# Multi-head attention, group normalisation and single-head attention over sixteen images

A Trainium2 kernel in raw Bass, and a series of changes to it. Each change is traced through the code, then its result is given.

The program for each engine runs a prologue, a looped body pass and a last pass over sixteen images, and each pass is a list of slots that name an attention tile, a filler projection, a statistics step and staging tasks. TensorE forms scores and projections in the two `ring` buffers and sums attention values in `acc`, while ScalarE and VectorE do the softmax and the evacuation, sharing the normalisation with GpSimd. Most matmul operands are held as a rounded high part, written by ScalarE, and a low part, written by VectorE or GpSimd by subtraction, and in `by_channel` and `by_token` three of the four cross products are summed. `x_stage` and `o_f` are reused in turn for loaded images, value stages, attention outputs and the two channel halves `h0` and `h1` of the normalised tensor. Explicit semaphores, most of whose awaited counts are computed from the slot lists, order the handovers between engines.

## The inputs

The reference program's inputs, by name, type and shape:

~~~text
x: float32 [16, 256, 32, 32]
L0_conv_Wp: float32 [768, 256]
L0_conv_bp: float32 [768]
L0_conv_Wo: float32 [256, 256]
L0_conv_bo: float32 [256]
L1_conv_norm_w: float32 [256]
L1_conv_norm_b: float32 [256]
L1_conv_qkv_w: float32 [768, 256]
L1_conv_proj_w: float32 [256, 256]
L1_conv_proj_b: float32 [256]
~~~

## The kernel

This version passes the check below. Parts that the changes do not touch are left out, as marked.

~~~python
import numpy as np
import concourse.bass as bass
import concourse.mybir as mybir
from contextlib import ExitStack
F32 = mybir.dt.float32
F32R = mybir.dt.float32r
ALU = mybir.AluOpType
ACT = mybir.ActivationFunctionType
AX = mybir.AxisListType
P = 128
B, C, HW = 16, 256, 32 * 32
HEADS, D = 4, 64
CC = C // P
JT = HW // P
HALF = 512
IT = HALF // P
GROUPS = 8
GSIZE = C // GROUPS
EPS = 1e-5
Q_SCALE = D ** -0.5
L1_SCALE = C ** -0.5
LEAD = 6
LAG = 2
POOL_NORM = (0, 1, 2)
PRO, BODY, LAST = "prologue", "body", "last"
LOOPS = B - 1
def heads(*hs):
    return [("H", h, c) for h in hs for c in range(2)]
L1_UNITS = [("L", 0, 1), ("L", 0, 0)]
REST_UNITS = [("H", 2, 1)] + heads(3)
NEXT_TILES = [(REST_UNITS[i // IT], i % IT) for i in range(LEAD)]
def tiles_of(units, gen):
    return [(u, it, gen) for u in units for it in range(IT)]
def make_slots(kind):
    first_units = heads(0, 1) + [("H", 2, 0)]
    if kind == PRO:
        lead_in, units, gap = 12 + LEAD, first_units, None
        fill = {0: "w0", 1: "w1", 2: "w2", 3: "w3", 4: "w4", 5: "w5",
                6: "K0", 7: "Q0", 8: "Va", 9: "Vb", 10: "Q1", 11: "K1"}
        stat = {}
        do = {2: ["x0"], 4: ["x1"], 13: ["VS"], 20: ["y0"], 24: ["y1"]}
    elif kind == BODY:
        lead_in, units, gap = 0, REST_UNITS + first_units + L1_UNITS, None
        fill = {0: "K0", 2: "Q0", 7: "Q1", 8: "Va", 10: "Vb", 12: "K1", 15: "W0", 16: "W1",
                23: "g0", 24: "g1", 28: "va", 30: "vb"}
        stat = {18: "G1", 19: "G2"}
        do = {0: ["O0"], 10: ["O1a"], 13: ["O1b"], 14: ["VS"], 16: ["s0"], 17: ["s1"],
              20: ["h0"], 21: ["h1"], 34: ["y0"], 37: ["y1"]}
    else:
        lead_in, units, gap = 0, REST_UNITS + L1_UNITS, (12, 14)
        fill = {14: "W0", 15: "W1", 18: "g0", 19: "g1", 20: "va", 22: "vb"}
        stat = {16: "G1", 17: "G2"}
        do = {0: ["O0"], 10: ["O1a"], 13: ["O1b"], 14: ["s0"], 15: ["s1"], 17: ["h0", "h1"]}
    real = tiles_of(units, 0)
    order = [None] * lead_in + real
    if gap:
        order = order[:gap[0]] + [None] * gap[1] + order[gap[0]:]
    following = [] if kind == LAST else [(u, it, 1) for u, it in NEXT_TILES]
    slots = []
    for s, t in enumerate(order):
        a = s + LEAD
        ahead = order[a] if a < len(order) else (following[a - len(order)] if a - len(order) < len(following) else None)
        slots.append(dict(tile=t, score=ahead, fill=fill.get(s), stat=stat.get(s),
                          do=do.get(s, [])))
    return slots
SLOTS = {k: make_slots(k) for k in (PRO, BODY, LAST)}
def value_slots(slots, s):
    out = [s - LAG] if s >= LAG and slots[s - LAG]["tile"] else []
    if s == len(slots) - 1:
        out += [k for k in range(s - LAG + 1, s + 1) if slots[k]["tile"]]
    return out
def finished(slots, s):
    return [slots[k]["tile"][0] for k in value_slots(slots, s) if slots[k]["tile"][1] == IT - 1]
def ring_order(kind):
    out = []
    for sl in SLOTS[kind]:
        out += [sl["fill"]] if sl["fill"] else []
        out += [sl["score"]] if sl["score"] else []
    return out
def softmax_tile(kind, s):
    if s == 0:
        return None if kind == PRO else (*NEXT_TILES[-1], 0)
    return SLOTS[kind][s - 1]["score"]
def norm_tile(kind, s):
    if s == 0:
        return None if kind == PRO else (*NEXT_TILES[-2], 0)
    return softmax_tile(kind, s - 1)
def softmax_order(kind):
    return [t for t in (softmax_tile(kind, s) for s in range(len(SLOTS[kind]))) if t]
def norm_order(kind):
    return [t for t in (norm_tile(kind, s) for s in range(len(SLOTS[kind]))) if t]
def per_slot(kind, of):
    return [x for s in range(len(SLOTS[kind])) for x in of(SLOTS[kind], s)]
def jts(slots, k):
    u, it, _ = slots[k]["tile"]
    return [(u, 2 * it), (u, 2 * it + 1)]
def order_of(pick):
    return {k: pick(k) for k in (PRO, BODY, LAST)}
def done_fills(kind, skip=()):
    return [sl["fill"] for sl in SLOTS[kind] if sl["fill"] and sl["fill"] not in skip]
def tasks(kind, names):
    return [d for sl in SLOTS[kind] for d in sl["do"] if d in names]
NEXT_X = ("y0", "y1")
NO_HI = ("W0", "W1")
ORDER = {
# ... lines 106 to 129 left out
    def __init__(self, kind, n):
        self.kind, self.n = kind, n
    def base(self, name):
        o = ORDER[name]
        if self.kind == PRO:
            return 0
        if self.kind == BODY:
            return self.n * len(o[BODY]) + len(o[PRO])
        return LOOPS * len(o[BODY]) + len(o[PRO]) - len([k for k in o[BODY] if k in NEXT_X])
    def back(self, name, key):
        before = [BODY] if self.kind == LAST else [PRO, BODY]
        found = {len(ORDER[name][k]) - ORDER[name][k].index(key) - 1 for k in before}
        assert len(found) == 1, (name, key, found)
        return found.pop()
    def of(self, name, key, previous=False):
        if previous:
            return self.base(name) - self.back(name, key)
        return self.base(name) + ORDER[name][self.kind].index(key) + 1
    def of_tile(self, name, tile):
        if tile in ORDER[name][self.kind]:
            return self.of(name, tile)
        return self.of(name, (tile[0], tile[1], 1), previous=True)
    def ring_buffer(self, key):
        first = 0 if self.kind == PRO else len(ORDER["ring_full"][PRO])
        return (first + ORDER["ring_full"][self.kind].index(key)) % 2
def build_program(nc, x, Wp, bp, Wo, bo, norm_w, norm_b, qkv_w, proj_w, proj_b, out):
# ... lines 156 to 158 left out
    with ctx:
        def sb(name, shape, dt=F32):
            return ctx.enter_context(nc.sbuf_tensor(name, shape, dt))
        def sem(name):
            return ctx.enter_context(nc.semaphore(name))
# ... lines 164 to 202 left out
        rstd = sb("rstd", [P, CC])
        ga = sb("ga", [P, CC])
        gam = sb("gam", [P, CC])
        gb = sb("gb", [P, CC])
        raw_wp = probs[:, 0:2, :].rearrange("p a (b c) -> p (a b) c", c=C)
        raw_wo = probs[:, 2, 0:2 * C].rearrange("p (a c) -> p a c", c=C)
# ... lines 209 to 211 left out
        ring = [ctx.enter_context(nc.psum_tensor(f"ring{i}", [P, HW], F32)) for i in range(2)]
        tbank = [ctx.enter_context(nc.psum_tensor(f"tbank{i}", [P, HALF], F32)) for i in range(2)]
        acc = [ctx.enter_context(nc.psum_tensor(f"acc{i}", [P, HALF], F32)) for i in range(2)]
        S = {name: sem(name) for name in ORDER}
        ring_full, t_full, pv_done = S["ring_full"], S["t_full"], S["pv_done"]
        max_done, exp_done, rden_done = S["max_done"], S["exp_done"], S["rden_done"]
        norm_act, norm_pool = S["norm_act"], S["norm_pool"]
        hi_done, lo_done, acc_lower, acc_done = S["hi_done"], S["lo_done"], S["acc_lower"], S["acc_done"]
        split_hi, split_lo, v3_lo, h_done = S["split_hi"], S["split_lo"], S["v3_lo"], S["h_done"]
        stat_full, stat_taken = S["stat_full"], S["stat_taken"]
        stats_done, dev_done, rstd_done = S["stats_done"], S["dev_done"], S["rstd_done"]
        thi_done, tlo_done = sem("thi_done"), sem("tlo_done")
        chain = sem("chain")
        x_loaded, resid_loaded = sem("x_loaded"), sem("resid_loaded")
        k_dup = [sem("k_dup0"), sem("k_dup1")]
        q_moved = [sem("q_moved0"), sem("q_moved1")]
        stored = sem("stored")
        w_loaded, vec_loaded, const_made, bias_scaled = sem("w_loaded"), sem("vec_loaded"), sem("const_made"), sem("bias_scaled")
        K_COPIES, Q_COPIES = 6, 3
        CHAIN = 5
        block = ctx.enter_context(nc.Block())
        def buf(unit, it):
            return unit[2] * IT + it
        def final_pass(kind, n):
            return kind == BODY and isinstance(n, int)
        def stage_tasks(sl, kind, n):
            return [d for d in sl["do"] if not (final_pass(kind, n) and d in NEXT_X)]
        def attention_part(name):
            half = "ab".find(name[2:]) if name[2:] else None
            return int(name[1]), slice(0, HW) if half is None else slice(half * HALF, (half + 1) * HALF)
        def image_passes(kind, n):
            return 0 if kind == PRO else n if kind == BODY else LOOPS
        def x_loads(kind, n, name):
            image = 0 if name[0] == "x" else 1 if kind == PRO else n + 2
            return 16 * (2 * image + int(name[1]) + 1)
        def projections(kind, n):
            return 1 if kind == PRO else n + 2
        def sp_part(sp, kind, n):
            at = At(kind, n)
            def load_x(image, cc):
                sp.dma_start(x_stage[:, :], x_t[image, cc]).then_inc(x_loaded, 16)
            low, high = slice(0, D), slice(D, 2 * D)
            def copy(dst, src, done):
                sp.dma_start(dst, src).then_inc(done, 16)
            def duplicate_k(pair):
                sp.wait_ge(lo_done, at.of("lo_done", f"K{pair}"))
                even, odd, done = 2 * pair, 2 * pair + 1, projections(kind, n) * K_COPIES * 16
                for k in (k_hh, k_ll):
                    for half in (low, high):
                        copy(k[half, odd, :].bitcast(F32), k[high, even, :].bitcast(F32), k_dup[pair])
                sp.wait_ge(k_dup[pair], done - 2 * 16)
                for k in (k_hh, k_ll):
                    copy(k[high, even, :].bitcast(F32), k[low, even, :].bitcast(F32), k_dup[pair])
            def stack_q(pair):
                sp.wait_ge(lo_done, at.of("lo_done", f"Q{pair}"))
                even, odd, done = 2 * pair, 2 * pair + 1, projections(kind, n) * Q_COPIES * 16
                copy(q_st[low, odd, :].bitcast(F32), q_st[high, even, :].bitcast(F32), q_moved[pair])
                copy(q_st[high, odd, :].bitcast(F32), o_f[high, 0, :], q_moved[pair])
                sp.wait_ge(q_moved[pair], done - 16)
                copy(q_st[high, even, :].bitcast(F32), o_f[low, 0, :], q_moved[pair])
            def load_residual(image):
                sp.wait_ge(stored, (image * 4 + 1) * 16)
                for cc in range(CC):
                    sp.dma_start(resid[:, cc, :], x_t[image, cc]).then_inc(resid_loaded, 16)
            if kind == PRO:
                sp.sem_inc(stored, 16)
# ... lines 278 to 291 left out
                for i, v in enumerate((bo, norm_w, norm_b, proj_b)):
                    sp.dma_start(vecs[:, i, :], v.rearrange("(a p) -> p a", p=P),
                                 allow_slow_non_contiguous=True).then_inc(vec_loaded, 16)
                sp.wait_ge(split_lo, at.of("split_lo", "x0"))
                load_x(0, 1)
            if kind == LAST:
# ... lines 298 to 305 left out
            if kind != LAST and not final_pass(kind, n):
# ... lines 307 to 309 left out
                else:
                    sp.wait_ge(split_lo, at.of("split_lo", "h1"))
                load_x(image, 0)
                sp.wait_ge(split_lo, at.of("split_lo", "y0"))
                load_x(image, 1)
            if kind != PRO:
                image = n if kind == BODY else B - 1
                for u in L1_UNITS:
                    sp.wait_ge(acc_done, at.of("acc_done", u))
                    cols = slice(u[2] * HALF, u[2] * HALF + HALF)
                    for cc in range(CC):
                        sp.dma_start(out_t[image, cc, :, cols], resid[:, cc, cols]).then_inc(stored, 16)
            if kind == LAST:
                sp.wait_ge(stored, (B * 4 + 1) * 16)
        def pe_part(pe, kind, n):
# ... lines 325 to 327 left out
            def products(dst, terms, start=True, stop=True):
                for i, (lhs, rhs) in enumerate(terms):
                    last = nc.tensor.matmul(dst, lhs, rhs, start=start and i == 0,
                                            stop=stop and i == len(terms) - 1)
                return last
# ... lines 333 to 369 left out
            def by_channel(dst, w_hi, w_lo, a_h, a_l):
                for j in range(2):
                    cols = slice(j * HALF, (j + 1) * HALF)
                    last = products(dst[:, cols], [
                        (l[cc], r[:, cc, cols]) for cc in range(CC)
                        for l, r in ((w_hi, a_h), (w_hi, a_l), (w_lo, a_h))])
                return last
            def by_token(dst, half, w_hi, w_lo):
                for t in range(JT // 2):
                    tok = slice((half * JT // 2 + t) * P, (half * JT // 2 + t + 1) * P)
                    last = products(dst[:, t * C:(t + 1) * C], [
                        (l[:, cc, tok], r[cc]) for cc in range(CC)
                        for l, r in ((chan_hi, w_hi), (chan_hi, w_lo), (chan_lo, w_hi))])
                return last
            def filler(name):
# ... lines 385 to 407 left out
                elif name[0] in "QK":
                    t, pair = "QK".index(name[0]), int(name[1])
                    if kind == PRO:
                        pe.wait_ge(split_hi, at.of("split_hi", "x1"))
                        pe.wait_ge(split_lo, at.of("split_lo", "x1"))
                    elif name == "K0":
                        pe.wait_ge(split_hi, at.base("split_hi"))
                        pe.wait_ge(split_lo, at.base("split_lo"))
                    cols = slice(pair * P, (pair + 1) * P)
                    last = by_channel(dst, [wp_hi[:, cc, t, cols] for cc in range(CC)],
# ... lines 418 to 421 left out
                elif name[0] == "W":
                    pe.wait_ge(split_hi, at.of("split_hi", "O1b"))
                    pe.wait_ge(split_lo, at.of("split_lo", "O1b"))
                    cols = slice(int(name[1]) * P, (int(name[1]) + 1) * P)
                    last = by_channel(dst, [wo_hi[:, cc, cols] for cc in range(CC)],
                                      [wo_lo[:, cc, cols] for cc in range(CC)], og_hi, og_lo)
                elif name[0] == "g":
                    pe.wait_ge(split_hi, at.of("split_hi", "h1"))
                    pe.wait_ge(split_lo, at.of("split_lo", "h1"))
                    cols = slice(int(name[1]) * P, (int(name[1]) + 1) * P)
                    last = by_channel(dst, [a_hi[:, cc, cols] for cc in range(CC)],
# ... lines 433 to 436 left out
                last.then_inc(ring_full, 1)
            def stat(name):
                if name == "G1":
                    pe.wait_ge(stats_done, at.of("stats_done", "s1"))
                    pe.wait_ge(acc_done, at.of("acc_done", ("H", 0, 0) if kind == BODY else ("H", 3, 1)))
                    moving = mv[:, :, 0]
                else:
                    pe.wait_ge(dev_done, at.of("dev_done", "dev"))
                    moving = spread[:, :]
                products(acc[0][:, 0:CC], [(gmean[:, :], moving)]).then_inc(stat_full, 1)
# ... lines 447 to 459 left out
            def values(s):
                order = ORDER["acc_done"][kind]
                for u, jt in jts(slots, s):
                    i = ORDER["t_full"][kind].index((u, jt))
                    first, final = jt == 0, jt == JT - 1
                    if first:
# ... lines 466 to 472 left out
                        if u == ("H", 0, 0):
                            pe.wait_ge(lo_done, at.of("lo_done", "Vb"))
                        if u == ("H", 1, 0) and kind == BODY or u == L1_UNITS[0] and kind == LAST:
                            pe.wait_ge(stat_taken, at.of("stat_taken", "G2"))
                        if u == ("H", 3, 0):
                            pe.wait_ge(v3_lo, at.base("v3_lo"))
# ... lines 479 to 514 left out
        def act_part(act, kind, n):
            at = At(kind, n)
            slots = SLOTS[kind]
            def upper(dst, src, **kw):
                return nc.scalar.activation(dst, src, ACT.Identity, **kw)
            def exponent(tile):
                u, it, _ = tile
                act.wait_ge(max_done, at.of("max_done", tile))
                free_probs(act, at, tile)
                b = buf(u, it)
                nc.scalar.activation(probs[:, b, :], ring[ring_of(at, tile)][:, :], ACT.Exp, bias=negmax[:, b:b + 1],
                                     accum_out=den[:, b:b + 1]).then_inc(exp_done, 1)
            def normalise(tile):
                b = buf(*tile[:2])
                act.wait_ge(rden_done, at.of("rden_done", tile))
                nc.scalar.activation(probs[:, b, :], probs[:, b, :], ACT.Copy,
                                     scale=rden[:, b:b + 1]).then_inc(norm_act, 1)
            def fill_hi(name):
# ... lines 533 to 546 left out
                elif name[0] in "QK":
# ... lines 548 to 552 left out
                    else:
                        if pair == 0:
                            act.wait_ge(ring_full, at.base("ring_full") - ring_back(at, (("H", 1, 1), IT - 1, 0)))
                        else:
                            act.wait_ge(ring_full, at.of("ring_full", (("H", 3, 1), IT - 1, 0)))
                        copied, copies = ((q_moved, Q_COPIES), (k_dup, K_COPIES))[t]
                        act.wait_ge(copied[pair], (projections(kind, n) - 1) * copies * 16)
                    last = upper(dst[:, 2 * pair, :], src[:, :], bias=bias0[:, t, pair:pair + 1])
                elif name[0] == "V":
                    half = "ab".index(name[1])
# ... lines 563 to 566 left out
                    for h in range(HEADS - 1):
                        upper(v_st[:, h, jt, 0:D], view[:, :, h, :])
                    stage = x_stage[:, 0:JT * D].rearrange("p (j d) -> p j d", d=D)
                    if name == "Va":
                        act.wait_ge(split_lo, at.of("split_lo", "x1") if kind == PRO else at.base("split_lo"))
                    last = nc.scalar.activation(stage[:, jt, :], view[:, :, HEADS - 1, :], ACT.Identity)
                elif name[0] == "g":
                    last = upper(og_hi[:, int(name[1]), :], src[:, :])
                else:
                    half = "ab".index(name[1])
                    last = upper(v1_hi[:, half * JT // 2:(half + 1) * JT // 2, :],
                                 src[:, :].rearrange("p (j c) -> p j c", c=C))
                last.then_inc(hi_done, 1)
            def task(name):
                if name[0] in "xy":
                    cc = int(name[1])
                    if name == "y0":
                        act.wait_ge(ring_full, at.of("ring_full", "K1" if kind == PRO else
                                                     (L1_UNITS[1], IT - 1, 0)))
                    act.wait_ge(x_loaded, x_loads(kind, n, name))
                    upper(chan_hi[:, cc, :], x_stage[:, :]).then_inc(split_hi, 1)
                elif name == "VS":
                    if kind == BODY:
                        act.wait_ge(pv_done, at.of("pv_done", (("H", 3, 1), JT - 1)))
                    act.wait_ge(hi_done, at.of("hi_done", "Vb"))
                    upper(v_st[:, HEADS - 1, :, 0:D],
                          x_stage[:, 0:JT * D].rearrange("p (j d) -> p j d", d=D)).then_inc(split_hi, 1)
                elif name[0] == "O":
                    if name == "O0":
                        act.wait_ge(acc_done, at.base("acc_done") - acc_back(at, ("H", 1, 1)))
                        act.wait_ge(ring_full, at.base("ring_full"))
                    else:
                        act.wait_ge(acc_done, at.of("acc_done", ("H", 3, "ab".index(name[2]))))
                    pair, cols = attention_part(name)
                    upper(og_hi[:, pair, cols], o_f[:, pair, cols]).then_inc(split_hi, 1)
                elif name in ("h0", "h1"):
                    cc = int(name[1])
                    act.wait_ge(h_done, at.of("h_done", name))
                    if kind == BODY and cc == 0:
                        act.wait_ge(ring_full, at.of("ring_full", "K1"))
                    upper(chan_hi[:, cc, :], (x_stage[:, :], o_f[:, 1, :])[cc]).then_inc(split_hi, 1)
            def take_lower(u):
                layer, h, c = u
                if layer == "L":
                    return
                act.wait_ge(pv_done, at.of("pv_done", (u, JT - 1)))
                if h == 0 and c == 0:
                    act.wait_ge(q_moved[1], projections(kind, n) * Q_COPIES * 16)
                if h == 2 and c == 0 and kind == BODY:
                    act.wait_ge(split_lo, at.of("split_lo", "h1"))
                nc.scalar.activation(o_f[D * (h % 2):D * (h % 2) + D, h // 2, c * HALF:(c + 1) * HALF],
                                     acc[c][D:2 * D, :], ACT.Identity).then_inc(acc_lower, 1)
            if kind == PRO:
                act.wait_ge(vec_loaded, 10 * 16)
                nc.scalar.activation(bias0[:, 0, :], bias0[:, 0, :], ACT.Copy, scale=Q_SCALE).then_inc(bias_scaled, 1)
            for s, sl in enumerate(slots):
                done = finished(slots, s)
                last_slot = s == len(slots) - 1
                for u in [] if last_slot else done:
                    take_lower(u)
                if sl["tile"]:
                    for u, jt in jts(slots, s):
                        i = ORDER["t_full"][kind].index((u, jt))
                        act.wait_ge(t_full, at.base("t_full") + i + 1)
                        if i >= 4 or kind != PRO:
                            act.wait_ge(pv_done, at.base("t_full") + i + 1 - 4)
                        upper(pt_hi[:, jt % 4, :], tbank[jt % 2][:, :]).then_inc(thi_done, 1)
                for u in done if last_slot else []:
                    take_lower(u)
                tile = norm_tile(kind, s)
                if tile and tile[1] not in POOL_NORM:
                    normalise(tile)
                tile = softmax_tile(kind, s)
                if tile:
                    exponent(tile)
                if sl["fill"] and sl["fill"] not in NO_HI:
                    fill_hi(sl["fill"])
                for name in stage_tasks(sl, kind, n):
                    task(name)
        def dve_part(dve, kind, n):
# ... lines 647 to 649 left out
            def link(instruction):
                links[0] += 1
                instruction.then_inc(chain, 1)
                dve.wait_ge(chain, image_passes(kind, n) * CHAIN + links[0])
            def lower(dst, src, hi, scale=None, bias=None):
                if scale is None and bias is None:
                    return nc.vector.tensor_tensor(dst, src, hi.bitcast(F32), ALU.subtract)
                if bias is None:
                    return nc.vector.scalar_tensor_tensor(dst, src, scale, hi.bitcast(F32), ALU.mult, ALU.subtract)
                return nc.vector.scalar_tensor_tensor(dst, src, bias, hi.bitcast(F32), ALU.add, ALU.subtract)
            def fill_lo(name):
                src = ring[at.ring_buffer(name)]
                if name in NO_HI:
                    dve.wait_ge(ring_full, at.of("ring_full", name))
                else:
                    dve.wait_ge(hi_done, at.of("hi_done", name))
                if name in ("w0", "w1"):
                    cc = int(name[1])
# ... lines 668 to 679 left out
                elif name[0] == "Q":
                    pair = int(name[1])
                    if pair == 1:
                        dve.wait_ge(q_moved[0], projections(kind, n) * Q_COPIES * 16)
                    elif kind == BODY:
                        dve.wait_ge(split_lo, at.of("split_lo", "O0"))
                    last = lower(o_f[:, 0, :], src[:, :], q_st[:, 2 * pair, :], bias=bias0[:, 0, pair:pair + 1])
                elif name[0] == "K":
                    pair = int(name[1])
                    last = lower(k_ll[:, 2 * pair, :], src[:, :], k_hh[:, 2 * pair, :], bias=bias0[:, 1, pair:pair + 1])
                elif name[0] == "V":
                    half = "ab".index(name[1])
# ... lines 692 to 695 left out
                elif name[0] == "W":
                    m = int(name[1])
                    dve.wait_ge(resid_loaded, (image_passes(kind, n) + 1) * CC * 16)
                    last = nc.vector.scalar_tensor_tensor(resid[:, m, :], src[:, :], vecs[:, 0, m:m + 1],
                                                          resid[:, m, :], ALU.add, ALU.add)
                elif name[0] == "g":
                    last = lower(og_lo[:, int(name[1]), :], src[:, :], og_hi[:, int(name[1]), :])
# ... lines 703 to 707 left out
            def take_stat(name):
                src = acc[0]
                dve.wait_ge(stat_full, at.of("stat_full", name))
                if name == "G2":
                    nc.vector.tensor_scalar(varp[:, :], src[:, 0:CC], EPS, None, ALU.add).then_inc(stat_taken, 1)
                    return
                nc.vector.tensor_copy(gm[:, :], src[:, 0:CC]).then_inc(stat_taken, 1)
                dve.wait_ge(stat_taken, at.of("stat_taken", "G1"))
                link(nc.vector.tensor_tensor(dev[:, :], mv[:, :, 0], gm[:, :], ALU.subtract))
                link(nc.vector.tensor_tensor(dev2[:, :], dev[:, :], dev[:, :], ALU.mult))
                nc.vector.tensor_tensor(spread[:, :], dev2[:, :], mv[:, :, 1], ALU.add).then_inc(dev_done, 1)
            def task(name):
                if name == "VS":
                    dve.wait_ge(split_hi, at.of("split_hi", "VS"))
                    stage = x_stage[:, 0:JT * D].rearrange("p (j d) -> p j d", d=D)
                    lower(v_st[:, HEADS - 1, :, D:2 * D], stage, v_st[:, HEADS - 1, :, 0:D]).then_inc(v3_lo, 1)
                elif name in ("s0", "s1"):
                    m = int(name[1])
                    dve.wait_ge(lo_done, at.of("lo_done", f"W{m}"))
                    nc.vector.bn_stats(bst[:, m, 0, :], resid[:, m, 0:HALF])
                    nc.vector.bn_stats(bst[:, m, 1, :], resid[:, m, HALF:HW])
                    dve.drain()
                    nc.vector.bn_aggr(mv[:, m, :], bst[:, m, :, :].rearrange("p a b -> p (a b)")).then_inc(stats_done, 1)
                elif name in ("h0", "h1"):
                    cc = int(name[1])
                    if cc == 0:
                        dve.wait_ge(rstd_done, at.of("rstd_done", "rstd"))
                        link(nc.vector.tensor_tensor(ga[:, :], rstd[:, :], vecs[:, 1, :], ALU.mult))
                        link(nc.vector.tensor_tensor(gam[:, :], gm[:, :], ga[:, :], ALU.mult))
                        link(nc.vector.tensor_tensor(gb[:, :], vecs[:, 2, :], gam[:, :], ALU.subtract))
                    nc.vector.tensor_scalar((x_stage[:, :], o_f[:, 1, :])[cc], resid[:, cc, :], ga[:, cc:cc + 1], gb[:, cc:cc + 1],
                                            ALU.mult, ALU.add).then_inc(h_done, 1)
            def take_result(u):
                layer, h, c = u
                cols = slice(c * HALF, (c + 1) * HALF)
                if layer == "H":
                    dve.wait_ge(acc_lower, at.of("acc_lower", u))
                    rows = slice(D * (h % 2), D * (h % 2) + D)
                    o = o_f[rows, h // 2, cols]
                    nc.vector.scalar_tensor_tensor(o, acc[c][0:D, :], bias0[rows, 2, h // 2:h // 2 + 1], o,
                                                   ALU.add, ALU.add).then_inc(acc_done, 1)
                else:
                    dve.wait_ge(pv_done, at.of("pv_done", (u, JT - 1)))
                    for m in range(CC):
                        last = nc.vector.scalar_tensor_tensor(resid[:, m, cols], acc[m][:, :], vecs[:, 3, m:m + 1],
                                                              resid[:, m, cols], ALU.add, ALU.add)
                    last.then_inc(acc_done, 1)
            if kind == PRO:
                dve.wait_ge(vec_loaded, 10 * 16)
            for s, sl in enumerate(slots):
                tile = softmax_tile(kind, s)
                if tile:
                    b = buf(*tile[:2])
                    dve.wait_ge(ring_full, ring_value(at, tile))
                    nc.vector.tensor_reduce(negmax[:, b:b + 1], ring[ring_of(at, tile)][:, :], axis=AX.X, op=ALU.max,
                                            negate=True).then_inc(max_done, 1)
                tile = norm_tile(kind, s)
                if tile:
                    b = buf(*tile[:2])
                    dve.wait_ge(exp_done, at.of_tile("exp_done", tile))
                    nc.vector.reciprocal(rden[:, b:b + 1], den[:, b:b + 1]).then_inc(rden_done, 1)
                done = finished(slots, s)
                urgent = s + 1 < len(slots) and any(
# ... lines 771 to 773 left out
                if sl["tile"]:
                    for u, jt in jts(slots, s):
                        i = ORDER["t_full"][kind].index((u, jt))
                        dve.wait_ge(thi_done, at.base("t_full") + i + 1)
                        lower(pt_lo[:, jt % 4, :], tbank[jt % 2][:, :], pt_hi[:, jt % 4, :]).then_inc(tlo_done, 1)
                for u in [] if urgent else done:
                    take_result(u)
                if sl["stat"]:
                    take_stat(sl["stat"])
                if sl["fill"]:
                    fill_lo(sl["fill"])
                for name in stage_tasks(sl, kind, n):
                    task(name)
        def pool_part(pool, kind, n):
            at = At(kind, n)
            slots = SLOTS[kind]
            if kind == PRO:
                pool.memset(ident[:, :], 0.0).then_inc(const_made, 1)
                pool.memset(gmean[:, :], 1.0 / GSIZE).then_inc(const_made, 1)
                pool.wait_ge(const_made, 2)
                pool.affine_select(out=ident[:, :], in_=ident[:, :], compare_op=ALU.not_equal, fill=1.0, base=0,
                                   pattern=[[-1, P]], channel_multiplier=1).then_inc(const_made, 1)
                g = gmean[:, :].rearrange("p (g c) -> p g c", c=GSIZE)
                pool.affine_select(out=g, in_=g, compare_op=ALU.is_ge, fill=0.0, base=0,
                                   pattern=[[-GSIZE, P // GSIZE], [0, GSIZE]], channel_multiplier=1).then_inc(const_made, 1)
                pool.wait_ge(const_made, 4)
                pool.affine_select(out=g, in_=g, compare_op=ALU.is_ge, fill=0.0, base=GSIZE - 1,
                                   pattern=[[GSIZE, P // GSIZE], [0, GSIZE]], channel_multiplier=-1).then_inc(const_made, 1)
            for s, sl in enumerate(slots):
                tile = norm_tile(kind, s)
                if tile and tile[1] in POOL_NORM:
                    b = buf(*tile[:2])
                    pool.wait_ge(rden_done, at.of("rden_done", tile))
                    pool.tensor_tensor(probs[:, b, :], probs[:, b, :], rden[:, b:b + 1].to_broadcast([P, HW]), ALU.mult).then_inc(norm_pool, 1)
                if sl["stat"] == "G2":
                    pool.wait_ge(stat_taken, at.of("stat_taken", "G2"))
                    pool.tensor_tensor(rstd[:, :], varp[:, :], mhalf[:, :], ALU.pow).then_inc(rstd_done, 1)
                for name in stage_tasks(sl, kind, n):
                    if name[0] in "xyOh":
                        if name[0] == "O":
                            cc, cols = attention_part(name)
                            hi, lo, src = og_hi, og_lo, o_f[:, cc, cols]
                        else:
                            cc, cols = int(name[1]), slice(0, HW)
                            hi, lo, src = chan_hi, chan_lo, o_f[:, 1, :] if name == "h1" else x_stage[:, :]
                        pool.wait_ge(split_hi, at.of("split_hi", name))
                        pool.tensor_tensor(lo[:, cc, cols], src, hi[:, cc, cols].bitcast(F32),
                                           ALU.subtract).then_inc(split_lo, 1)
        def ring_back(at, key):
            before = [BODY] if at.kind == LAST else [PRO, BODY]
            found = {len(ORDER["ring_full"][k]) - ORDER["ring_full"][k].index(key) - 1
                     for k in before if key in ORDER["ring_full"][k]}
            return min(found)
        def acc_back(at, unit):
            before = [BODY] if at.kind == LAST else [PRO, BODY]
            return min(len(ORDER["acc_done"][k]) - ORDER["acc_done"][k].index(unit) - 1 for k in before)
        def ring_value(at, tile):
            if tile in ORDER["ring_full"][at.kind]:
                return at.of("ring_full", tile)
            return at.of("ring_full", (tile[0], tile[1], 1), previous=True)
        def ring_of(at, tile):
            if tile in ORDER["ring_full"][at.kind]:
                return at.ring_buffer(tile)
            first = 0 if at.kind == PRO else len(ORDER["ring_full"][PRO])
            return (first - 1 - at.back("ring_full", (tile[0], tile[1], 1))) % 2
        def free_probs(act, at, tile):
# ... lines 840 to 852 left out
        def whole(engine, part):
            part(engine, PRO, 0)
            with engine.Fori(0, LOOPS - 1) as n:
                part(engine, BODY, n)
            part(engine, BODY, LOOPS - 1)
            part(engine, LAST, B - 1)
        @block.sync
        def _(sp):
            whole(sp, sp_part)
        @block.gpsimd
        def _(pool):
            whole(pool, pool_part)
        @block.scalar
        def _(act):
            whole(act, act_part)
        @block.vector
        def _(dve):
            whole(dve, dve_part)
        @block.tensor
        def _(pe):
            whole(pe, pe_part)
_INS = ['x', 'L0_conv_Wp', 'L0_conv_bp', 'L0_conv_Wo', 'L0_conv_bo', 'L1_conv_norm_w', 'L1_conv_norm_b',
        'L1_conv_qkv_w', 'L1_conv_proj_w', 'L1_conv_proj_b']
_OUTS = [((B, C, 32, 32), 'float32')]
def kernel(**inputs):
# ... lines 878 to 883 left out
    for name in _INS:
        a = _np.ascontiguousarray(inputs[name])
        arrays[f"in_{name}_dram"] = a
        args.append(nc.dram_tensor(f"in_{name}_dram", a.shape, _mybir.dt.from_np(a.dtype), kind="ExternalInput").ap())
    for i, (shape, dtype) in enumerate(_OUTS):
        dt = _mybir.dt.from_np(_np.dtype(dtype))
        args.append(nc.dram_tensor(f"out_{i}_dram", shape, dt, kind="ExternalOutput").ap())
# ... lines 891 to 895 left out
~~~

## The check

Each version is built for the chip and then run in the instruction-level simulator with its race detector on. The run must end, and the outputs must be finite and agree with the reference within bounds. A version can fail by a data race (a PSUM bank conflict among them), a semaphore race, a deadlock, NaN or inf, wrong values, a read of memory that it has not written, or a refusal by the build. The simulator fills memory that was never written with NaN and refuses most reads of bytes that still belong to an earlier tile.

## Change 1, to the kernel above

~~~diff
--- before.py
+++ after.py
@@ -41,11 +41,11 @@
         do = {2: ["x0"], 4: ["x1"], 13: ["VS"], 20: ["y0"], 24: ["y1"]}
     elif kind == BODY:
         lead_in, units, gap = 0, REST_UNITS + first_units + L1_UNITS, None
-        fill = {0: "K0", 2: "Q0", 7: "Q1", 8: "Va", 10: "Vb", 12: "K1", 15: "W0", 16: "W1",
+        fill = {0: "K0", 2: "Q0", 7: "Q1", 8: "Va", 10: "Vb", 12: "K1", 15: "W0", 17: "W1",
                 23: "g0", 24: "g1", 28: "va", 30: "vb"}
-        stat = {18: "G1", 19: "G2"}
-        do = {0: ["O0"], 10: ["O1a"], 13: ["O1b"], 14: ["VS"], 16: ["s0"], 17: ["s1"],
-              20: ["h0"], 21: ["h1"], 34: ["y0"], 37: ["y1"]}
+        stat = {19: "G1", 20: "G2"}
+        do = {0: ["O0"], 10: ["O1a"], 13: ["O1b"], 14: ["VS"], 16: ["s0"], 18: ["s1"],
+              21: ["h0"], 22: ["h1"], 34: ["y0"], 37: ["y1"]}
     else:
         lead_in, units, gap = 0, REST_UNITS + L1_UNITS, (12, 14)
         fill = {14: "W0", 15: "W1", 18: "g0", 19: "g1", 20: "va", 22: "vb"}
@@ -604,7 +604,7 @@
                     act.wait_ge(h_done, at.of("h_done", name))
                     if kind == BODY and cc == 0:
                         act.wait_ge(ring_full, at.of("ring_full", "K1"))
-                    upper(chan_hi[:, cc, :], (x_stage[:, :], o_f[:, 1, :])[cc]).then_inc(split_hi, 1)
+                    upper(chan_hi[:, cc, :], x_stage[:, :]).then_inc(split_hi, 1)
             def take_lower(u):
                 layer, h, c = u
                 if layer == "L":
@@ -613,7 +613,7 @@
                 if h == 0 and c == 0:
                     act.wait_ge(q_moved[1], projections(kind, n) * Q_COPIES * 16)
                 if h == 2 and c == 0 and kind == BODY:
-                    act.wait_ge(split_lo, at.of("split_lo", "h1"))
+                    act.wait_ge(split_lo, at.of("split_lo", "O1b"))
                 nc.scalar.activation(o_f[D * (h % 2):D * (h % 2) + D, h // 2, c * HALF:(c + 1) * HALF],
                                      acc[c][D:2 * D, :], ACT.Identity).then_inc(acc_lower, 1)
             if kind == PRO:
~~~

The change moves `W1`, `s1`, `G1`, `G2`, `h0` and `h1` one slot later in the body, takes `h1`'s high part from `x_stage`, and makes `take_lower` wait for `O1b`. Two things are to be checked: whether `chan_hi` plus `chan_lo` still represents `h1` within the bounds, and whether every access of `o_f[:, 1, :]` for `h1` precedes `take_lower`'s write for `("H", 2, 0)`.

ScalarE now rounds `h0` from `x_stage` into `chan_hi[:, 1, :]`, and GpSimd stores `o_f[:, 1, :]` minus that value in `chan_lo[:, 1, :]`. Their sum is `h1`, up to the rounding of the low part. The terms `((chan_hi, w_hi), (chan_hi, w_lo), (chan_lo, w_hi))` omit only low times `w_lo`. That low part is now as large as an activation, but `w_lo` is what one rounding leaves of a weight, so the loss is one rounding of the product. The value stays `h1` within bounds.

VectorE's write of `o_f[:, 1, :]` precedes `h_done`, which ScalarE awaits before `split_hi` releases GpSimd's read. Unit `("H", 2, 0)` fills slots 28 to 31, so with `LAG = 2` its `take_lower` comes at slot 33. TensorE's `g0`, slot 23, awaits `split_lo` for `h1` before adding to `ring_full`. The score after it in `ring_order` gates `max_done`, which ScalarE's `exponent` awaits at slot 24. Both accesses therefore precede slot 33.

Verdict: it passes the check.

Result: the version passed the check.

## Change 2, to the kernel above

~~~diff
--- before.py
+++ after.py
@@ -234,6 +234,10 @@
             return unit[2] * IT + it
         def final_pass(kind, n):
             return kind == BODY and isinstance(n, int)
+        def stage_of(name):
+            return o_f[:, 1, :] if name in ("x1", "h1") else x_stage[:, :]
+        def lower_q(pair):
+            return x_stage[:, :] if pair == 1 else o_f[:, 0, :]
         def stage_tasks(sl, kind, n):
             return [d for d in sl["do"] if not (final_pass(kind, n) and d in NEXT_X)]
         def attention_part(name):
@@ -242,7 +246,9 @@
         def image_passes(kind, n):
             return 0 if kind == PRO else n if kind == BODY else LOOPS
         def x_loads(kind, n, name):
-            image = 0 if name[0] == "x" else 1 if kind == PRO else n + 2
+            if name[0] == "x":
+                return 16 * CC
+            image = 1 if kind == PRO else n + 2
             return 16 * (2 * image + int(name[1]) + 1)
         def projections(kind, n):
             return 1 if kind == PRO else n + 2
~~~

The change adds the helpers `stage_of` and `lower_q` and makes `x_loads` return `16 * CC` for both `x0` and `x1`. Two things are to be checked: whether `x_loaded` can reach the awaited count for each of these tasks given the `split_lo` wait before `load_x(0, 1)`, and whether the buffers named by the helpers match those that the existing loads and splits use.

Each `load_x` adds 16 to `x_loaded`, and `16 * CC` is 32, so `x0` now awaits two loads. The second is `load_x(0, 1)`, which stands behind `sp.wait_ge(split_lo, at.of("split_lo", "x0"))`; every later load follows it in the SyncE program. GpSimd adds that `split_lo` count only after `split_hi` for `x0`, and ScalarE adds that only after its wait on `x_loaded`. With one load in, `x_loaded` stands at 16 of 32. SyncE waits for GpSimd, GpSimd for ScalarE, and ScalarE for SyncE: the circle is closed.

ScalarE holds at `x0` in prologue slot 2, after `w0`, `w1` and `w2`. It never reaches `w3`, so VectorE stops at `hi_done` for `w3`.

`stage_of("x1")` names `o_f[:, 1, :]`, while `load_x` and both splits of `x1` use the single `x_stage`. `lower_q(1)` names `x_stage`, while `fill_lo` writes `o_f[:, 0, :]` for both pairs. The diff calls neither helper, so these mismatches move no data, but the one shared buffer is why the second load must wait.

Verdict: it deadlocks.

Result: the version deadlocked.

~~~text
DeadlockException: Deadlock detected!
simulate(): machine quiescent with 33 timeline(s) still parked — deadlock:
  core 0 I-2303: parked on SemWait { wait: SyncWait { sync_type: semaphore, id: 108, ant_name: Some("hi_done"), wait_mode: sem_ge_imm, wait_value: Some(4), wait_reg: None }, receive_overhead_ns: 7 }
  core 0 I-2305: parked on DeviceAcquire { device: Engine { engine: DVE, component: WAIT_STAGE }, role: OTHER, parts: DeviceParts { mask: 65535, mode: 0 } }
  core 0 I-2307: parked on DeviceAcquire { device: Engine { engine: DVE, component: WAIT_STAGE }, role: OTHER, parts: DeviceParts { mask: 65535, mode: 0 } }
  core 0 I-2309: parked on DeviceAcquire { device: Engine { engine: DVE, component: WAIT_STAGE }, role: OTHER, parts: DeviceParts { mask: 65535, mode: 0 } }
[cut]
~~~

## Change 3, on top of change 1

~~~diff
--- before.py
+++ after.py
@@ -735,7 +735,9 @@
                         link(nc.vector.tensor_tensor(ga[:, :], rstd[:, :], vecs[:, 1, :], ALU.mult))
                         link(nc.vector.tensor_tensor(gam[:, :], gm[:, :], ga[:, :], ALU.mult))
                         link(nc.vector.tensor_tensor(gb[:, :], vecs[:, 2, :], gam[:, :], ALU.subtract))
-                    nc.vector.tensor_scalar((x_stage[:, :], o_f[:, 1, :])[cc], resid[:, cc, :], ga[:, cc:cc + 1], gb[:, cc:cc + 1],
+                    else:
+                        dve.wait_ge(split_lo, at.of("split_lo", "h0"))
+                    nc.vector.tensor_scalar(x_stage[:, :], resid[:, cc, :], ga[:, cc:cc + 1], gb[:, cc:cc + 1],
                                             ALU.mult, ALU.add).then_inc(h_done, 1)
             def take_result(u):
                 layer, h, c = u
@@ -815,7 +817,7 @@
                             hi, lo, src = og_hi, og_lo, o_f[:, cc, cols]
                         else:
                             cc, cols = int(name[1]), slice(0, HW)
-                            hi, lo, src = chan_hi, chan_lo, o_f[:, 1, :] if name == "h1" else x_stage[:, :]
+                            hi, lo, src = chan_hi, chan_lo, x_stage[:, :]
                         pool.wait_ge(split_hi, at.of("split_hi", name))
                         pool.tensor_tensor(lo[:, cc, cols], src, hi[:, cc, cols].bitcast(F32),
                                            ALU.subtract).then_inc(split_lo, 1)
~~~

The change writes `h1` to `x_stage` after a VectorE wait on `split_lo` for `h0`, and GpSimd reads `h1` from there. Two things are to be checked: whether that wait covers both the ScalarE and GpSimd reads of `h0` before `x_stage` is overwritten, and whether GpSimd can reach `h0`'s subtraction in body and last passes without needing anything VectorE issues after the wait.

ScalarE's `upper` adds to `split_hi` when its read of `x_stage` for `h0` completes. GpSimd awaits that count, subtracts from `x_stage`, and then adds to `split_lo`: the fourth increment of a body pass, after `O0`, `O1a` and `O1b`. The wait in the `else:` branch therefore covers both reads before `tensor_scalar` overwrites the buffer. ScalarE then awaits `h_done` for `h1`, and GpSimd awaits `split_hi`, so both parts come from `h1`.

In the body `h0` is at slot 21 and `h1` at 22. VectorE reaches the slot 22 tasks after `thi_done` for that slot, which ScalarE signals behind its slot 21 tasks; the Trainium skill's page "PSUM — Partial Sum Buffer" calls its queue strict FIFO. GpSimd up to its `h0` needs `rden_done`, `stat_taken` and `split_hi`, all issued by then.

In the last pass both tasks share slot 17, inside the gap, with no tile or softmax. ScalarE needs `h_done` for `h0` and GpSimd needs `stat_taken` for `G2`; VectorE issues both ahead of its wait. No circle forms.

Verdict: it passes the check.

Result: the version passed the check.

## Change 4, on top of change 1

~~~diff
--- before.py
+++ after.py
@@ -815,7 +815,7 @@
                             hi, lo, src = og_hi, og_lo, o_f[:, cc, cols]
                         else:
                             cc, cols = int(name[1]), slice(0, HW)
-                            hi, lo, src = chan_hi, chan_lo, o_f[:, 1, :] if name == "h1" else x_stage[:, :]
+                            hi, lo, src = chan_hi, chan_lo, x_stage[:, :]
                         pool.wait_ge(split_hi, at.of("split_hi", name))
                         pool.tensor_tensor(lo[:, cc, cols], src, hi[:, cc, cols].bitcast(F32),
                                            ALU.subtract).then_inc(split_lo, 1)
~~~

The change makes the GpSimd low-part subtraction for `h1` read `x_stage` instead of `o_f[:, 1, :]`. Two things are to be checked: whether `x_stage` holds the `h1` that `tensor_scalar` in `dve_part` produces when the `chan_hi` and `chan_lo` parts are taken, and whether `tensor_scalar`'s write of `o_f[:, 1, :]` is ordered before `take_lower`'s write for `("H", 2, 0)`.

VectorE's line `nc.vector.tensor_scalar((x_stage[:, :], o_f[:, 1, :])[cc], resid[:, cc, :], ...)` puts `h0` in `x_stage` and `h1` in `o_f[:, 1, :]`. In the version it starts from, ScalarE already takes `chan_hi[:, 1, :]` from `x_stage`, and only GpSimd's subtraction brings `h1` into the pair. Now that subtraction reads `x_stage` too. The high part is `h0` rounded and the low part is `h0` minus that rounding, so the pair for cc 1 represents `h0` exactly as the pair for cc 0 does. No remaining reader of `o_f[:, 1, :]` uses `h1`, and `by_token` sums `h0` against both halves of the weights.

The write of `h1` into `o_f[:, 1, :]` carries `then_inc(h_done, 1)`. ScalarE runs `act.wait_ge(h_done, at.of("h_done", name))` for `h1` at body slot 22 and issues `take_lower` for `("H", 2, 0)` at slot 33, so the write is complete first. The ordering is intact, and `h1`, the normalised channels 128 to 255, is lost from the products of the second layer.

Verdict: it gives wrong values.

Result: the version gave wrong values.

~~~text
output 0 (16, 256, 32, 32): relative error 1.527e-01 (under 2e-2 is asked for); farthest at (5, 95, 1, 9): 5.244154930114746 for 2.119969129562378
~~~

## Change 5, to the kernel above

~~~diff
--- before.py
+++ after.py
@@ -604,7 +604,7 @@
                     act.wait_ge(h_done, at.of("h_done", name))
                     if kind == BODY and cc == 0:
                         act.wait_ge(ring_full, at.of("ring_full", "K1"))
-                    upper(chan_hi[:, cc, :], (x_stage[:, :], o_f[:, 1, :])[cc]).then_inc(split_hi, 1)
+                    upper(chan_hi[:, cc, :], x_stage[:, :]).then_inc(split_hi, 1)
             def take_lower(u):
                 layer, h, c = u
                 if layer == "L":
@@ -735,7 +735,9 @@
                         link(nc.vector.tensor_tensor(ga[:, :], rstd[:, :], vecs[:, 1, :], ALU.mult))
                         link(nc.vector.tensor_tensor(gam[:, :], gm[:, :], ga[:, :], ALU.mult))
                         link(nc.vector.tensor_tensor(gb[:, :], vecs[:, 2, :], gam[:, :], ALU.subtract))
-                    nc.vector.tensor_scalar((x_stage[:, :], o_f[:, 1, :])[cc], resid[:, cc, :], ga[:, cc:cc + 1], gb[:, cc:cc + 1],
+                    else:
+                        dve.wait_ge(split_lo, at.of("split_lo", "h0"))
+                    nc.vector.tensor_scalar(x_stage[:, :], resid[:, cc, :], ga[:, cc:cc + 1], gb[:, cc:cc + 1],
                                             ALU.mult, ALU.add).then_inc(h_done, 1)
             def take_result(u):
                 layer, h, c = u
@@ -815,7 +817,7 @@
                             hi, lo, src = og_hi, og_lo, o_f[:, cc, cols]
                         else:
                             cc, cols = int(name[1]), slice(0, HW)
-                            hi, lo, src = chan_hi, chan_lo, o_f[:, 1, :] if name == "h1" else x_stage[:, :]
+                            hi, lo, src = chan_hi, chan_lo, x_stage[:, :]
                         pool.wait_ge(split_hi, at.of("split_hi", name))
                         pool.tensor_tensor(lo[:, cc, cols], src, hi[:, cc, cols].bitcast(F32),
                                            ALU.subtract).then_inc(split_lo, 1)
~~~

The change stages `h1` in `x_stage` for its writer and both readers, with VectorE waiting on `split_lo` for `h0` before the write. Two things are to be checked: whether both reads of `h0` are complete when that wait passes, and whether the engines that must advance `split_lo` to `h0` can do so while VectorE is held, in the body and in the last pass.

`h0` in `x_stage` has two readers. ScalarE's `upper` signals `split_hi`; GpSimd awaits that count, reads `x_stage` and `chan_hi[:, 0, :]`, and signals `split_lo`. One `split_lo` count for `h0` thus implies that both reads are complete, and VectorE awaits it before writing `h1` over the buffer. `h_done` for `h1` then releases ScalarE, and `split_hi` releases GpSimd. The next `load_x(image, 0)` awaits `split_lo` for `h1`, so both parts are taken from the right tensor.

In the body `h0` stands at slot 20 and `h1` at slot 21. VectorE passes `thi_done` for the slot 21 tile before its tasks, and ScalarE issues that transfer after its `h0` split. GpSimd's `h0` needs `rden_done` from slot 20, `stat_taken` from slot 19 and that `split_hi`; none comes from behind the wait.

In the last pass both tasks are at slot 17, where `gap` `(12, 14)` leaves no tile. VectorE issues `take_stat("G2")` and the `h0` write first, which is all that ScalarE and GpSimd require of VectorE at that slot to advance `split_lo`.

Verdict: it passes the check.

Result: the version passed the check.
